# A change to a kernel

A Trainium2 kernel in Tile for eight cores. Each change is traced through the code before it is run; then its result is given, and at the end why.

## The inputs

From the reference program:

~~~python
kernel_name = 'mk_seq_preln_d1_jaxref_r8_77fbf1'
_drawn_inputs = setup_float32
def setup_float32(seed: int=0):
    np.random.seed(seed)
    _w = jnp.asarray
    def _L0_attn_setup():
        import jax, jax.numpy as jnp
        import numpy as np
        N_HEADS = 16
        key = jax.random.key(0)
        ks = jax.random.split(key, 9)
        B, S, D = (2, 256, 256)
        s = 0.02
        return {'X': jax.random.normal(ks[0], (B, S, D), jnp.float32), 'Wq': jax.random.normal(ks[1], (D, D), jnp.float32) * s, 'bq': jax.random.normal(ks[2], (D,), jnp.float32) * s, 'Wk': jax.random.normal(ks[3], (D, D), jnp.float32) * s, 'bk': jax.random.normal(ks[4], (D,), jnp.float32) * s, 'Wv': jax.random.normal(ks[5], (D, D), jnp.float32) * s, 'bv': jax.random.normal(ks[6], (D,), jnp.float32) * s, 'Wo': jax.random.normal(ks[7], (D, D), jnp.float32) * s, 'bo': jax.random.normal(ks[8], (D,), jnp.float32) * s}
    _L0_attn_in = _L0_attn_setup()
    def _L0_ffn_setup():
        import jax, jax.numpy as jnp
        import numpy as np
        K_TOP = 2
        key = jax.random.key(0)
        k0, k1, k2 = jax.random.split(key, 3)
        B, S, D, E, F = (4, 256, 256, 8, 256)
        x = jax.random.normal(k0, (B, S, D), dtype=jnp.float32)
        Wr = jax.random.normal(k1, (D, E), dtype=jnp.float32) * 0.02
        We = jax.random.normal(k2, (E, D, F), dtype=jnp.float32) * 0.02
        be = jnp.zeros((E, F), dtype=jnp.float32)
        return {'x': x, 'Wr': Wr, 'We': We, 'be': be}
    _L0_ffn_in = _L0_ffn_setup()
    _d = {'L0_attn_X': _L0_attn_in['X'], 'L0_attn_Wq': _L0_attn_in['Wq'], 'L0_attn_bq': _L0_attn_in['bq'], 'L0_attn_Wk': _L0_attn_in['Wk'], 'L0_attn_bk': _L0_attn_in['bk'], 'L0_attn_Wv': _L0_attn_in['Wv'], 'L0_attn_bv': _L0_attn_in['bv'], 'L0_attn_Wo': _L0_attn_in['Wo'], 'L0_attn_bo': _L0_attn_in['bo'], 'L0_ffn_Wr': _L0_ffn_in['Wr'], 'L0_ffn_We': _L0_ffn_in['We'], 'L0_ffn_be': _L0_ffn_in['be']}
    _x0 = _d['L0_attn_X']
    _d['L0_attn_X'] = jax.random.normal(jax.random.fold_in(jax.random.key(0), 1), (1, 2048, 256), dtype=_x0.dtype)
    del _x0
    return _d
def setup_float32(seed=0):
    import zlib
    import numpy as np
    out = dict(_drawn_inputs(seed))
    spreads = {'L0_ffn_be': (0.0, 0.1)}
    factors = {'L0_attn_Wq': 8.0,
     'L0_attn_bq': 8.0,
     'L0_attn_Wk': 8.0,
     'L0_attn_bk': 8.0,
     'L0_attn_Wv': 4.347,
     'L0_attn_bv': 2.722}
    for name, (base, spread) in spreads.items():
        noise = np.random.default_rng([zlib.crc32(name.encode()), seed]).standard_normal(out[name].shape)
        drawn = base * np.exp(spread * noise) if base else spread * noise
        out[name] = jnp.asarray(drawn.astype(out[name].dtype))
    for name, factor in factors.items():
        out[name] = (out[name] * factor).astype(out[name].dtype)
    return out
def setup_inputs():
    return {k: jnp.asarray(v).astype(jnp.bfloat16) for k, v in setup_float32(0).items()}
~~~

## The kernel

This version passes the check below.

~~~python
import math
from concourse import bass, mybir
from concourse.libnrt import CoreAddress, get_dma_mask_from_physical, logical_to_physical_core_id
F32 = mybir.dt.float32
BF16 = mybir.dt.bfloat16
F16 = mybir.dt.float16
I32 = mybir.dt.int32
ACT = mybir.ActivationFunctionType
ALU = mybir.AluOpType
S, D, H, DH, E = 2048, 256, 16, 16, 8
P = 128
EPS = 1e-5
NEG = -1.0e9
SHIFT = 45.0
DEN_LO, DEN_HI = 1.2e-32, 1.0e33
SAFE = P
def input_shard_spec():
    return {}
def kernel(tc, ins, outs):
    nc = tc.nc
    X = ins["L0_attn_X"][0]
    out = outs[0]
    Wq, Wk, Wv, Wo = (ins["L0_attn_W" + n][:] for n in "qkvo")
    bq, bv, bo = (ins["L0_attn_b" + n][:] for n in "qvo")
    Wr, We, be = (ins["L0_ffn_" + n][:] for n in ("Wr", "We", "be"))
    with (
        tc.sbuf_pool(name="const", bufs=1) as cp,
        tc.sbuf_pool(name="work", bufs=2) as wp,
        tc.psum_pool(name="sc", bufs=2) as scp,
        tc.psum_pool(name="oa", bufs=1) as oap,
        tc.psum_pool(name="wk", bufs=2) as wkp,
    ):
        with tc.manual_schedule():
            body(tc, nc, X, out, (Wq, Wk, Wv, Wo), (bq, bv, bo), (Wr, We, be), cp, wp, scp, oap, wkp)
def body(tc, nc, X, out, attn_w, attn_b, ffn, cp, wp, scp, oap, wkp):
    Wq, Wk, Wv, Wo = attn_w
    bq, bv, bo = attn_b
    Wr, We, be = ffn
    V, A, G, T, SP = nc.vector, nc.scalar, nc.gpsimd, nc.tensor, nc.sync
    A.preload_act_table_set("natural_log_exp_and_others")
    xq = [cp.tile([P, D], BF16, name=f"xq{t}") for t in range(2)]
    xk = [cp.tile([P, 4, D], BF16, name=f"xk{q}") for q in range(4)]
    w_sb = {n: cp.tile([P, 2, D], BF16, name=f"w{n}") for n in "qkvo"}
    bqc = cp.tile([P, 2], BF16, name="bqc")
    bvb = cp.tile([P, D], BF16, name="bvb")
    bo_z = cp.tile([P, D], BF16, name="bo_z")
    wr_sb = cp.tile([P, 2, E], BF16, name="wr_sb")
    we_sb = cp.tile([P, 2, E, D], BF16, name="we_sb")
    be_sb = cp.tile([E, D], BF16, name="be_sb")
    Xk = X.rearrange("(q j p) d -> q p j d", q=4, p=P)
    Xq = X.rearrange("(t p c) d -> c t p d", t=2, c=8)
    def wsrc(w):
        return w.rearrange("(a p) d -> p a d", p=P)
    A.dma_start(out=w_sb["q"][:], in_=wsrc(Wq))
    A.dma_start(out=xk[0][:, 0, :], in_=Xk[0][:, 0, :])
    A.dma_start(out=w_sb["k"][:], in_=wsrc(Wk))
    pid = SP.partition_id()
    SP.dma_start(out=xq[0][:], in_=Xq[bass.ds(pid, 1)][0, 0])
    SP.dma_start(out=bqc[:], in_=bq.rearrange("(a p) -> p a", p=P))
    SP.dma_start(out=xk[0][:, 1:4, :], in_=Xk[0][:, 1:4, :])
    SP.dma_start(out=w_sb["v"][:], in_=wsrc(Wv))
    SP.dma_start(out=xq[1][:], in_=Xq[bass.ds(pid, 1)][0, 1])
    SP.dma_start(out=bvb[:], in_=bv.partition_broadcast(P))
    SP.dma_start(out=xk[1][:], in_=Xk[1])
    SP.dma_start(out=w_sb["o"][:], in_=wsrc(Wo))
    SP.dma_start(out=xk[2][:], in_=Xk[2])
    SP.dma_start(out=xk[3][:], in_=Xk[3])
    SP.dma_start(out=wr_sb[:], in_=Wr.rearrange("(a p) e -> p a e", p=P))
    SP.dma_start(out=be_sb[:], in_=be)
    for a in range(2):
        SP.dma_start(out=we_sb[:, a], in_=We.rearrange("e (a p) f -> a p e f", p=P)[a])
    warm = cp.tile([P, 512], BF16, name="warm")
    G.memset(warm[:], 0.0)
    identf = cp.tile([P, P], F16, name="identf")
    identb = cp.tile([P, P], BF16, name="identb")
    for t in (identb, identf):
        G.memset(t[:], 0.0)
        G.affine_select(out=t[:], in_=t[:], compare_op=ALU.not_equal, fill=1.0, base=0,
                        pattern=[[-1, P]], channel_multiplier=1)
    epst = cp.tile([P, 1], F32, name="epst")
    G.memset(epst[:], EPS)
    hsel = cp.tile([P, 4, 1], F32, name="hsel")
    G.memset(hsel[:], 1.0)
    for half in range(2):
        sl = slice(64 * half, 64 * half + 64)
        G.affine_select(out=hsel[sl], in_=hsel[sl], compare_op=ALU.is_ge, fill=0.0, base=0,
                        pattern=[[-16, 4], [0, 1]], channel_multiplier=1)
        G.affine_select(out=hsel[sl], in_=hsel[sl], compare_op=ALU.is_ge, fill=0.0, base=15,
                        pattern=[[16, 4], [0, 1]], channel_multiplier=-1)
    bqf = cp.tile([P, 2], F32, name="bqf")
    W0 = P + 8
    mt = cp.tile([P, W0], F32, name="mt")
    kind = cp.tile([P, P], BF16, name="kind")
    qind = cp.tile([P, 4, 16], BF16, name="qind")
    G.memset(mt[:], 0.0)
    G.memset(qind[:], 0.0)
    for half in range(2):
        sl = slice(64 * half, 64 * half + 64)
        G.affine_select(out=mt[sl], in_=mt[sl], compare_op=ALU.is_ge, fill=NEG, base=7,
                        pattern=[[-1, W0]], channel_multiplier=8)
        G.affine_select(out=qind[sl], in_=qind[sl], compare_op=ALU.not_equal, fill=1.0, base=0,
                        pattern=[[0, 4], [-1, 16]], channel_multiplier=1)
    gpid = G.partition_id()
    G.tensor_copy(out=kind[:], in_=mt[:, bass.ds(7 - gpid, P)])
    G.tensor_copy(out=bqf[:], in_=bqc[:])
    vp = [cp.tile([P, 4, H, 32], BF16, name=f"vp{q}") for q in range(4)]
    iota8 = cp.tile([P, E], F32, name="iota8")
    row0 = cp.tile([P, P], BF16, name="row0")
    ones = cp.tile([P, 1], F16, name="ones")
    G.memset(ones[:], 1.0)
    ok = [cp.tile([P, 4, 4, 1], F16, name=f"ok{t}") for t in range(2)]
    flag = [cp.tile([1, 1], I32, name=f"flag{t}") for t in range(2)]
    wT = {n: cp.tile([P, 2, D], BF16, name=f"wT{n}") for n in "qkvo"}
    def transpose_w(n, eng, early=False):
        if early:
            ps = scp.tile([P, 2, 2, D], BF16, name="sc")[:, 0]
        else:
            ps = wkp.tile([P, 2, D], BF16, name="wk")[:]
        for a in range(2):
            for b in range(2):
                T.transpose(ps[:, b, a * P:(a + 1) * P], w_sb[n][:, a, b * P:(b + 1) * P], identb[:])
        evac(eng, wT[n][:], ps)
    def evac(eng, dst, src):
        if eng is A:
            A.copy(out=dst, in_=src)
        else:
            V.tensor_copy(out=dst, in_=src)
    def stats(*pairs):
        sts = [wp.tile([P, 6], F32, name="st1", bufs=8) for _ in pairs]
        for st, (_, src) in zip(sts, pairs):
            V.bn_stats(out=st[:], in_=src)
        for st, (dst, _) in zip(sts, pairs):
            V.bn_aggr(out=dst, in_=st[:])
    class Norm:
        def __init__(self, n, name):
            self.mv = cp.tile([P, n, 2], F32, name="mv" + name)
            self.r = cp.tile([P, n], F32, name="r" + name)
            self.nm = cp.tile([P, n], F32, name="n" + name)
        def nmr(self):
            G.tensor_tensor(out=self.nm[:], in0=self.mv[:, :, 0], in1=self.r[:], op=ALU.mult)
            G.tensor_scalar(out=self.nm[:], in0=self.nm[:], scalar1=-1.0, scalar2=None, op0=ALU.mult)
        def rstd(self):
            A.activation(self.r[:], self.mv[:, :, 1], ACT.Ln, bias=epst[:, 0:1])
            A.activation(self.r[:], self.r[:], ACT.Exp, scale=-0.5)
        def apply(self, eng, i, dst, src):
            if eng is G:
                G.tensor_scalar(out=dst, in0=src, scalar1=self.r[:, i:i + 1], scalar2=self.nm[:, i:i + 1],
                                op0=ALU.mult, op1=ALU.add)
            else:
                eng.tensor_scalar(out=dst, in0=src, scalar1=self.mv[:, i, 0:1], scalar2=self.r[:, i:i + 1],
                                  op0=ALU.subtract, op1=ALU.mult)
    n_first = Norm(2, "f")
    n_k1 = Norm(1, "k01")
    n_k0 = Norm(2, "k0")
    n_q1 = Norm(1, "q1")
    n_k = {q: Norm(4, f"k{q}") for q in (1, 2, 3)}
    xqh = [cp.tile([P, D], F16, name=f"xqh{t}") for t in range(2)]
    xqT = [cp.tile([P, 2, P], F16, name=f"xqT{t}") for t in range(2)]
    qz = [[cp.tile([P, 4, P], F16, name=f"qz{t}{ch}") for ch in range(2)] for t in range(2)]
    def q_T(t):
        ps = wkp.tile([P, 2, P], F16, name="wk")
        for b in range(2):
            T.transpose(ps[:, b, :], xqh[t][:, b * P:(b + 1) * P], identf[:])
        V.tensor_copy(out=xqT[t][:], in_=ps[:])
    def q_proj(t):
        ps = wkp.tile([P, 2, 1, P], F32, name="wk")
        for ch in range(2):
            for b in range(2):
                T.matmul(ps[:, ch, 0, :], lhsT=wT["q"][:, b, ch * P:(ch + 1) * P], rhs=xqT[t][:, b, :],
                         start=(b == 0), stop=(b == 1))
        return ps
    def q_pad(t, ch, ps):
        V.scalar_tensor_tensor(
            out=qz[t][ch][:], in0=ps[:, ch].to_broadcast([P, 4, P]), scalar=bqf[:, ch:ch + 1],
            in1=hsel[:].to_broadcast([P, 4, P]), op0=ALU.add, op1=ALU.mult)
    xh = [[cp.tile([P, D], F16, name=f"xh{j}") for j in range(4 * q, 4 * q + 4)] for q in range(4)]
    xT = [cp.tile([P, 2, 4 * P], F16, name=f"xT{q}") for q in range(4)]
    kT = [cp.tile([P, 2, 4 * P], F16, name=f"kT{q}") for q in range(4)]
    def key_T(q, lo, hi, eng=V):
        n = hi - lo
        ps = wkp.tile([P, 2, n * P], F16, name="wk")
        for i in range(n):
            for b in range(2):
                T.transpose(ps[:, b, i * P:(i + 1) * P], xh[q][lo + i][:, b * P:(b + 1) * P], identf[:])
        evac(eng, xT[q][:, :, lo * P:hi * P], ps[:])
    def key_k(q, ch, lo=0, hi=4, eng=V):
        chs = [ch] if ch is not None else [0, 1]
        n = hi - lo
        ps = wkp.tile([P, len(chs), n * P], F32, name="wk")
        for i, c in enumerate(chs):
            for b in range(2):
                T.matmul(ps[:, i], lhsT=wT["k"][:, b, c * P:(c + 1) * P], rhs=xT[q][:, b, lo * P:hi * P],
                         start=(b == 0), stop=(b == 1))
        evac(eng, kT[q][:, chs[0]:chs[-1] + 1, lo * P:hi * P], ps[:])
    def key_v(q, lo, hi):
        n = hi - lo
        ps = wkp.tile([P, n, H, DH], F32, name="wk")
        for i in range(n):
            for b in range(2):
                T.matmul(ps[:, i], lhsT=xT[q][:, b, (lo + i) * P:(lo + i + 1) * P], rhs=wT["v"][:, b, :],
                         start=(b == 0), stop=(b == 1))
        V.tensor_tensor(
            out=vp[q][:, lo:hi, :, 0:16], in0=ps[:],
            in1=bvb[:].rearrange("p (o h d) -> p o h d", o=1, d=DH).to_broadcast([P, n, H, DH]), op=ALU.add)
    def key_stats(q, lo=0, hi=4):
        stats(*[(n_k[q].mv[:, i, :], xk[q][:, i, :]) for i in range(lo, hi)])
    def key_norm(q):
        n_k[q].rstd()
        n_k[q].nmr()
        for i in range(4):
            n_k[q].apply(G, i, xh[q][i][:], xk[q][:, i, :])
    spin_ps = []
    def spin(n, width=512):
        ps = spin_ps[-1]
        for _ in range(n):
            T.matmul(ps[:, 0:width], lhsT=warm[:, 0:P], rhs=warm[:, 0:width], start=True, stop=True,
                     skip_group_check=True)
    spin_ps.append(oap.tile([P, 4, P], F32, name="oacc1")[:].rearrange("p a b -> p (a b)"))
    spin(5)
    stats((n_first.mv[:, 1, :], xk[0][:, 0, :]))
    transpose_w("q", A, True)
    transpose_w("k", A, True)
    stats((n_first.mv[:, 0, :], xq[0][:]))
    n_first.rstd()
    stats((n_k1.mv[:, 0, :], xk[0][:, 1, :]))
    n_k1.rstd()
    spin(2)
    n_first.apply(V, 0, xqh[0][:], xq[0][:])
    n_first.apply(V, 1, xh[0][0][:], xk[0][:, 0, :])
    n_k1.nmr()
    n_k1.apply(G, 0, xh[0][1][:], xk[0][:, 1, :])
    q_T(0)
    key_T(0, 0, 1, A)
    stats((n_k0.mv[:, 0, :], xk[0][:, 2, :]))
    spin(2)
    ps_q = q_proj(0)
    q_pad(0, 0, ps_q)
    key_k(0, None, 0, 1, A)
    key_T(0, 1, 2, A)
    spin(2)
    G.memset(vp[0][:, :, :, 16:32], 1.0)
    G.memset(bo_z[:], 0.0)
    G.memset(row0[:], 0.0)
    G.memset(row0[0:1, :], 1.0)
    SP.dma_start(out=bo_z[0:1, :], in_=bo.unsqueeze(0))
    for q in range(1, 4):
        G.memset(vp[q][:, :, :, 16:32], 1.0)
    mine = [cp.tile([P, D], BF16, name=f"mine{t}") for t in range(2)]
    every = [cp.tile([P, 7, D], BF16, name=f"every{t}") for t in range(2)]
    for t in range(2):
        G.memset(every[t][:], 0.0)
    ov = out[0].rearrange("(t p c) d -> t p c d", t=2, c=8)
    coll = tc.collective(replica_groups=[list(range(8))], shared_outs=[e[:] for e in every], sems=2)
    cc = coll.__enter__()
    def send(t):
        for arm in tc.SwitchCoreId([mybir.EngineType.Pool], n=128):
            rank = arm.logical % 8
            base = arm.logical - rank
            dst = logical_to_physical_core_id(base, arm.node_id_4)
            if rank:
                peer = CoreAddress.from_physical(dst)
                cc.remote_dma(
                    every[t][:, rank - 1, :], mine[t][:], remote_sem=cc.sems[t], pid=peer.pnc,
                    routing_id=peer.rid, dma_engine_mask=get_dma_mask_from_physical(arm.pa.phys, dst))
            else:
                cc.wait_entry_barrier(synchronizes=[every[t][:]])
                inc = 0
                for r in range(1, 8):
                    src = logical_to_physical_core_id(base + r, arm.node_id_4)
                    inc += get_dma_mask_from_physical(src, dst).bit_count()
                cc.wait_inc(cc.sems[t], inc, acquire=[every[t][:]])
    oacc = [oap.tile([P, 4, P], F32, name=f"oacc{t}") for t in range(2)]
    def head_of(g, m):
        return (g // 2) * 8 + 2 * m + (g % 2)
    def one(t, j):
        w = P - max(16 * j - P * t, 0)
        return [(t, j, w, (0, 1))] if w <= 64 else [(t, j, w, (0,)), (t, j, w, (1,))]
    def mix(*blocks):
        return [u for b in blocks for u in b]
    units = mix(*[one(0, j) for j in range(4)], *[one(1, j) for j in range(3)])
    for j, half in zip((4, 5, 6, 7), one(1, 3) + one(1, 4)):
        units += one(0, j) + [half]
    units += mix(*[one(1, j) for j in range(5, 10)])
    for j, half in zip((12, 13), one(1, 10)):
        units += one(1, j) + [half]
    units += mix(*[one(1, j) for j in (11, 14, 15)])
    n_u = len(units)
    ptiles = {}
    def scores(u):
        t, j, w, chs = units[u]
        q, jj = divmod(j, 4)
        diag = j >= 8 * t
        ps = scp.tile([P, 2, 512], F32, name="sc")
        for ci, ch in enumerate(chs):
            for rt in range(2):
                rows = slice(64 * rt, 64 * rt + 64)
                o = ps[:, rt, ci * 4 * w:(ci + 1) * 4 * w].rearrange("p (a w) -> p a w", w=w)
                T.matmul(o, lhsT=kT[q][rows, ch, jj * P:(jj + 1) * P], rhs=qz[t][ch][rows, :, P - w:P],
                         start=(ci == 0), stop=not diag, skip_group_check=True)
                if diag:
                    T.matmul(o[:, :, 0:16], lhsT=kind[rows, :], rhs=qind[rows, :, :],
                             start=False, stop=True, skip_group_check=True)
        units_ps[u] = ps
        if u >= 2:
            exps(u)
    units_ps = {}
    def exps(u):
        t, j, w, chs = units[u]
        ps = units_ps.pop(u)
        n = len(chs)
        pt = wp.tile([P, 2, 4 * n * w], BF16, name="pt", bufs=6)
        A.activation(pt[:], ps[:, :, 0:4 * n * w], ACT.Exp, scale=0.25, bias=-SHIFT)
        ptiles[u] = pt
    started = set()
    def pv(u):
        t, j, w, chs = units[u]
        q, jj = divmod(j, 4)
        pt = ptiles.pop(u)
        for ci, ch in enumerate(chs):
            for gi in range(2):
                for m in range(4):
                    rt, a = m // 2, 2 * (m % 2) + gi
                    key = (t, m)
                    lo = ci * 4 * w + a * w
                    T.matmul(oacc[t][32 * m:32 * m + 32, 2 * ch + gi, P - w:P],
                             lhsT=vp[q][:, jj, head_of(2 * ch + gi, m), :], rhs=pt[:, rt, lo:lo + w],
                             start=key not in started, stop=True, skip_group_check=True)
                    started.add(key)
    class Tail:
        def __init__(self, t, tag=""):
            self.t = t
            self.tag = tag
            mk = lambda shape, dt, name: cp.tile(shape, dt, name=f"{name}_{t}{tag}")
            self.oT = mk([P, 2, P], BF16, "oT")
            self.x2 = mk([P, D], F32, "x2")
            self.mv = mk([P, 2], F32, "mv")
            self.rs = mk([P, 1], F32, "rs")
            self.sd = mk([P, 1], F32, "sd")
            self.lnv = mk([P, 1], F32, "lnv")
            self.x2c = mk([P, D], F16, "x2c")
            self.x2T = mk([P, 2, P], F16, "x2T")
            self.mx = mk([P, 8], F32, "mx")
            self.sub = mk([P, E + 6], F32, "sub")
            self.top = mk([P, 8], F32, "top")
            self.rep = mk([P, E + 6], F32, "rep")
            G.memset(self.sub[:, E:E + 6], 1.0)
            G.memset(self.top[:, 2:8], 1.0)
            self.el = mk([P, E], F32, "el")
            self.num = mk([P, E], F32, "num")
            self.numS = mk([P, E], F16, "numS")
            self.den = mk([P, 1], F32, "den")
            self.rd = mk([P, 1], F32, "rd")
            self.gT = mk([E, P], F16, "gT")
        def norm(self, b0, b1, tr=None):
            t, n = self.t, b1 - b0
            given = tr is not None
            if not given:
                tr = cp.tile([P, 4, n, 32], F32, name=f"tr{t}{b0}")
            rec = cp.tile([P, 4, n, 1], F32, name=f"rec{t}{b0}{self.tag}")
            on = cp.tile([P, 2, n, 2, 16], BF16, name=f"on{t}{b0}{self.tag}")
            if given:
                pass
            elif n == 4:
                V.transpose(out=tr[:].rearrange("p g b r -> p (g b r)"),
                            in_=oacc[t][:].rearrange("p g q -> p (g q)"))
            else:
                V.transpose(out=tr[:].rearrange("p g b r -> p g (b r)"), in_=oacc[t][:, :, 32 * b0:32 * b1])
            V.reciprocal(out=rec[:], in_=tr[:, :, :, 16:17])
            self.tr = tr
            for gp in range(2):
                V.tensor_tensor(
                    out=on[:, gp].rearrange("p b g d -> p g b d"), in0=tr[:, 2 * gp:2 * gp + 2, :, 0:16],
                    in1=rec[:, 2 * gp:2 * gp + 2].to_broadcast([P, 2, n, 16]), op=ALU.mult)
            if n == 4:
                V.transpose(out=self.oT[:].rearrange("p g q -> p (g q)"),
                            in_=on[:].rearrange("p h b g d -> p (h b g d)"))
            else:
                V.transpose(out=self.oT[:, :, 32 * b0:32 * b1], in_=on[:].rearrange("p h b g d -> p h (b g d)"))
        def check(self, b0, b1):
            den = self.tr[:, :, :, 16:17]
            dst = ok[self.t][:, :, b0:b1]
            V.scalar_tensor_tensor(out=dst, in0=den, scalar=DEN_HI, in1=den, op0=ALU.min, op1=ALU.is_equal)
            V.scalar_tensor_tensor(out=dst, in0=den, scalar=DEN_LO, in1=dst, op0=ALU.is_ge, op1=ALU.mult)
        def pre_out(self, pool, name):
            self.psa_t = pool.tile([P, 4, P], F32, name=name)
            self.psa = self.psa_t[:].rearrange("p a b -> p (a b)")[:, 0:D]
            T.matmul(self.psa, lhsT=identb[:], rhs=xq[self.t][:], start=True, stop=False)
            T.matmul(self.psa, lhsT=row0[:], rhs=bo_z[:], start=False, stop=False)
        def proj(self):
            for gp in range(2):
                T.matmul(self.psa, lhsT=self.oT[:, gp, :], rhs=wT["o"][:, gp, :], start=False, stop=(gp == 1))
        def center(self, keep):
            src = self.psa
            stats((self.mv[:], src))
            V.tensor_scalar(out=self.x2c[:], in0=src, scalar1=self.mv[:, 0:1], scalar2=None, op0=ALU.subtract)
            if keep:
                self.keep()
        def keep(self):
            V.tensor_copy(out=self.x2[:], in_=self.psa)
        def rstd(self):
            A.activation(self.lnv[:], self.mv[:, 1:2], ACT.Ln, bias=epst[:, 0:1])
            A.activation(self.rs[:], self.lnv[:], ACT.Exp, scale=-0.5)
            A.activation(self.sd[:], self.lnv[:], ACT.Exp, scale=0.5)
        def xpose(self):
            ps = wkp.tile([P, 2, P], F16, name="wk")
            for b in range(2):
                T.transpose(ps[:, b, :], self.x2c[:, b * P:(b + 1) * P], identf[:])
            V.tensor_copy(out=self.x2T[:], in_=ps[:])
        def logits(self):
            self.psl = wkp.tile([P, E], F32, name="wk")
            for b in range(2):
                T.matmul(self.psl[:], lhsT=self.x2T[:, b, :], rhs=wr_sb[:, b, :],
                         start=(b == 0), stop=(b == 1))
        def route_a(self):
            V.max(out=self.mx[:], in_=self.psl[:])
            V.tensor_scalar(out=self.sub[:, 0:E], in0=self.psl[:], scalar1=self.mx[:, 0:1], scalar2=None,
                            op0=ALU.subtract)
            V.tensor_scalar(out=self.top[:, 0:2], in0=self.mx[:, 0:2], scalar1=self.mx[:, 0:1], scalar2=None,
                            op0=ALU.subtract)
            V.match_replace(out=self.rep[:], in_to_replace=self.top[:], in_values=self.sub[:], imm_value=2.0)
        def route_b(self):
            A.activation(self.el[:], self.sub[:, 0:E], ACT.Exp, scale=self.rs[:, 0:1])
        def route_c(self):
            V.scalar_tensor_tensor(out=self.num[:], in0=self.rep[:, 0:E], scalar=2.0, in1=self.el[:],
                                   op0=ALU.is_equal, op1=ALU.mult)
            G.tensor_tensor(out=self.numS[:], in0=self.num[:], in1=self.sd[:].to_broadcast([P, E]), op=ALU.mult)
        def route_d(self):
            V.tensor_reduce(out=self.den[:], in_=self.num[:], op=ALU.add, axis=mybir.AxisListType.X)
            V.reciprocal(out=self.rd[:], in_=self.den[:])
            V.tensor_tensor(out=self.rd[:], in0=self.rd[:], in1=self.rs[:], op=ALU.mult)
        def gate_T(self, eng=V):
            ps = wkp.tile([E, P], F16, name="wk")
            T.transpose(ps[:], self.numS[:], identf[:])
            evac(eng, self.gT[:], ps[:])
        def expert_mm(self, ep, ps):
            for b in range(2):
                T.matmul(ps, lhsT=self.x2T[:, b, :],
                         rhs=we_sb[:, b, 2 * ep:2 * ep + 2, :].rearrange("p e f -> p (e f)"),
                         start=(b == 0), stop=(b == 1))
        def bias_mm(self, ps, start=True):
            T.matmul(ps, lhsT=self.gT[:], rhs=be_sb[:], start=start, stop=True)
    tails = [Tail(0), Tail(1)]
    t0, t1 = tails
    def proj_of(tl):
        tl.pre_out(wkp, "wk")
        tl.proj()
        tl.center(True)
    def logits_of(tl):
        tl.logits()
        tl.route_a()
    def gates_of(tl):
        tl.route_b()
        tl.route_c()
        tl.route_d()
    def bias_of(tl):
        ps = wkp.tile([P, D], F32, name="wk")
        tl.bias_mm(ps[:])
        if tl.t and tl.tag:
            V.tensor_tensor(out=gsum[0], in0=ps[:], in1=tl.acc[:], op=ALU.add)
            V.tensor_copy(out=t1.rd[:], in_=tl.rd[:])
            V.tensor_copy(out=t1.x2[:], in_=tl.x2[:])
            return
        nxt = wp.tile([P, D], F32, name="acc")
        V.tensor_tensor(out=nxt[:], in0=ps[:], in1=tl.acc[:], op=ALU.add)
        V.scalar_tensor_tensor(out=mine[tl.t][:], in0=nxt[:], scalar=tl.rd[:, 0:1], in1=tl.x2[:],
                               op0=ALU.mult, op1=ALU.add)
    def expert_of(tl, ep):
        ps = wkp.tile([P, 2, D], F32, name="wk")
        tl.expert_mm(ep, ps[:].rearrange("p e f -> p (e f)"))
        for k in range(2):
            e = 2 * ep + k
            nxt = wp.tile([P, D], F32, name="acc")
            if e == 0:
                V.tensor_scalar(out=nxt[:], in0=ps[:, k, :], scalar1=tl.num[:, 0:1], scalar2=None, op0=ALU.mult)
            else:
                V.scalar_tensor_tensor(out=nxt[:], in0=ps[:, k, :], scalar=tl.num[:, e:e + 1], in1=tl.acc[:],
                                       op0=ALU.mult, op1=ALU.add)
            tl.acc = nxt
    def guard(t):
        ps = wkp.tile([1, 16], F32, name="wk")
        T.matmul(ps[:], lhsT=ones[:], rhs=ok[t][:].rearrange("p g b o -> p (g b o)"), start=True, stop=True)
        V.tensor_reduce(out=flag[t][:], in_=ps[:], op=ALU.min, axis=mybir.AxisListType.X)
    def exact(t):
        with tc.sbuf_pool(name=f"exact{t}", bufs=1) as xp:
            exact_body(t, xp)
    def exact_body(t, xp):
        wide = (t + 1) * 1024
        mtx = xp.tile([P, wide + 8], F32, name=f"mtx{t}")
        mask = xp.tile([P, wide], F32, name=f"mask{t}")
        G.memset(mtx[:], 0.0)
        G.affine_select(out=mtx[:], in_=mtx[:], compare_op=ALU.is_ge, fill=NEG, base=7 + 1024 * t,
                        pattern=[[-1, wide + 8]], channel_multiplier=8)
        G.tensor_copy(out=mask[:], in_=mtx[:, bass.ds(7 - gpid, wide)])
        qa = xp.tile([P, 2, 4, P], F16, name=f"qa{t}")
        for ch in range(2):
            G.tensor_copy(out=qa[:, ch], in_=qz[t][ch][:])
        tr = cp.tile([P, 4, 4, 32], F32, name=f"trx{t}")
        with tc.For_i(0, 2) as ch:
            with tc.For_i(0, 2) as gi:
                qs = xp.tile([P, 2, 1, P], F16, name=f"qs{t}")
                ks = xp.tile([P, 1, wide], F16, name=f"ks{t}")
                vs = xp.tile([P, wide // P, 1, 4, 1, 32], BF16, name=f"vs{t}")
                for i in range(2):
                    G.tensor_copy(out=qs[:, i], in_=qa[:, bass.ds(ch, 1), bass.ds(2 * i + gi, 1), :])
                for i in range(wide // 512):
                    G.tensor_copy(out=ks[:, :, 512 * i:512 * i + 512], in_=kT[i][:, bass.ds(ch, 1), :])
                    G.tensor_copy(
                        out=vs[:, 4 * i:4 * i + 4],
                        in_=vp[i][:].rearrange("p j (h m l) d -> p j h m l d", h=2, m=4)[
                            :, :, bass.ds(ch, 1), :, bass.ds(gi, 1), :])
                acc = oap.tile([P, 4, P], F32, name="oacc0")
                for m in range(4):
                    rt = m // 2
                    rows = slice(64 * rt, 64 * rt + 64)
                    sx = xp.tile([P, wide], F32, name=f"sx{t}")
                    for i in range(t + 1):
                        ps = scp.tile([P, 2, 512], F32, name="sc")
                        for k in range(2):
                            T.matmul(ps[:, k], lhsT=qs[rows, m % 2, 0, :],
                                     rhs=ks[rows, 0, 512 * (2 * i + k):512 * (2 * i + k + 1)], start=True, stop=True)
                        V.tensor_tensor(
                            out=sx[:, 1024 * i:1024 * i + 1024], in0=ps[:].rearrange("p a b -> p (a b)"),
                            in1=mask[:, 1024 * i:1024 * i + 1024], op=ALU.add)
                    top = xp.tile([P, 1], F32, name="topx")
                    V.tensor_reduce(out=top[:], in_=sx[:], op=ALU.max, axis=mybir.AxisListType.X)
                    V.tensor_scalar(out=top[:], in0=top[:], scalar1=-0.25, scalar2=None, op0=ALU.mult)
                    px = xp.tile([P, wide], BF16, name=f"px{t}")
                    A.activation(px[:], sx[:], ACT.Exp, scale=0.25, bias=top[:, 0:1])
                    for i in range(wide // 512):
                        ps = wkp.tile([P, 4, P], BF16, name="wk")
                        for k in range(4):
                            T.transpose(ps[:, k], px[:, 512 * i + P * k:512 * i + P * k + P], identb[:])
                        pT = xp.tile([P, 4, P], BF16, name="pTx")
                        V.tensor_copy(out=pT[:], in_=ps[:])
                        for k in range(4):
                            T.matmul(acc[32 * m:32 * m + 32, 0, :],
                                     lhsT=vs[:, 4 * i + k, 0, m, 0, :], rhs=pT[:, k],
                                     start=(i == 0 and k == 0), stop=True, skip_group_check=True)
                V.transpose(out=tr[:, bass.ds(2 * ch + gi, 1)].rearrange("p g b r -> p (g b r)"), in_=acc[:, 0, :])
        tl = Tail(t, "x")
        tl.norm(0, 4, tr)
        proj_of(tl)
        tl.rstd()
        tl.xpose()
        logits_of(tl)
        gates_of(tl)
        for ep in range(4):
            expert_of(tl, ep)
        tl.gate_T()
        bias_of(tl)
    five = (mybir.EngineType.SP, mybir.EngineType.PE, mybir.EngineType.DVE, mybir.EngineType.Activation, mybir.EngineType.Pool)
    safe_of = {}
    gsum = []
    def load_flag(t):
        safe_of[t] = nc.values_load(flag[t][:], engines=five, min_val=0, max_val=P)
    def fallback(t):
        safe = safe_of[t]
        with tc.If(safe >= SAFE, preferred_fallthrough_block=False) as is_safe:
            pass
        with is_safe.Else():
            exact(t)
    bg = {}
    def at(p, f, *a):
        bg.setdefault(p, []).append((f, a))
    def q1_proj():
        ps = q_proj(1)
        q_pad(1, 0, ps)
        q_pad(1, 1, ps)
    def q1_norm():
        n_q1.rstd()
        n_q1.apply(V, 0, xqh[1][:], xq[1][:])
    def quad_T(q):
        key_T(q, 0, 2)
        key_T(q, 2, 4)
    def t0_mid():
        t0.xpose()
        quad_T(3)
        logits_of(t0)
    for p, steps in {
        0: [(stats, (n_q1.mv[:, 0, :], xq[1][:])), (q1_norm,), (key_stats, 1, 0, 2)],
        1: [(q_T, 1), (key_v, 0, 2, 4), (key_stats, 1, 2, 4)],
        2: [(q1_proj,), (key_norm, 1)],
        3: [(transpose_w, "o", V), (quad_T, 1)],
        4: [(key_k, 1, 0), (key_stats, 2)],
        5: [(key_k, 1, 1), (key_norm, 2)],
        6: [(key_v, 1, 0, 2), (key_T, 2, 0, 2)],
        7: [(key_v, 1, 2, 4), (key_T, 2, 2, 4)],
        8: [(key_k, 2, 0), (key_stats, 3)],
        9: [(key_k, 2, 1), (key_norm, 3)],
        10: [(key_v, 2, 0, 2), (t0.norm, 0, 4), (t0.check, 0, 4)],
        11: [(key_v, 2, 2, 4), (proj_of, t0)],
        12: [(t0.rstd,), (t0_mid,)],
        13: [(key_k, 3, 0), (gates_of, t0), (expert_of, t0, 0)],
        14: [(key_k, 3, 1), (guard, 0)],
        15: [(key_v, 3, 0, 2), (expert_of, t0, 1)],
        16: [(key_v, 3, 2, 4), (expert_of, t0, 2)],
        17: [(t0.gate_T,), (expert_of, t0, 3), (bias_of, t0), (load_flag, 0)],
        18: [(t1.norm, 0, 3), (t1.check, 0, 3)],
    }.items():
        for f, *a in steps:
            at(p, f, *a)
    scores(0)
    stats((n_k0.mv[:, 1, :], xk[0][:, 3, :]))
    n_k0.rstd()
    exps(0)
    q_pad(0, 1, ps_q)
    key_k(0, None, 1, 2)
    spin(1)
    scores(1)
    exps(1)
    for i in (2, 3):
        n_k0.apply(V, i - 2, xh[0][i][:], xk[0][:, i, :])
    transpose_w("v", V)
    key_T(0, 2, 4)
    spin(1)
    scores(2)
    key_k(0, 0, 2, 4)
    key_k(0, 1, 2, 4)
    spin(1)
    scores(3)
    key_v(0, 0, 2)
    for p in range(n_u // 2):
        for u in (2 * p + 2, 2 * p + 3):
            if 4 <= u < n_u:
                scores(u)
        for u in ((), (0, 1), (2, 3), (4, 5), (6, 7, 8, 9))[p] if p < 5 else (2 * p, 2 * p + 1):
            pv(u)
        for f, a in bg.pop(p, []):
            f(*a)
    t1.norm(3, 4)
    fallback(0)
    t1.pre_out(oap, "oacc0")
    send(0)
    SP.dma_start(out=ov[0][:, 0:1], in_=mine[0][:].rearrange("p (o d) -> p o d", o=1))
    SP.dma_start(out=ov[0][:, 1:8], in_=every[0][:])
    spin_ps.append(wkp.tile([P, 512], F32, name="wk")[:])
    spin(6)
    t1.proj()
    t1.center(True)
    t1.check(3, 4)
    spin(3)
    t1.rstd()
    t1.xpose()
    t1.logits()
    pse = []
    for half in range(2):
        ps = scp.tile([P, 2, 512], F32, name="sc")
        pse.append(ps[:].rearrange("p a (e f) -> p (a e) f", f=D))
        for k in range(2):
            t1.expert_mm(2 * half + k, ps[:, k])
    guard(1)
    t1.route_a()
    t1.route_b()
    t1.route_c()
    gsum.append(oap.tile([P, 4, P], F32, name="oacc1")[:].rearrange("p a b -> p (a b)")[:, 0:D])
    tmp = [cp.tile([P, D], BF16, name=f"tmp{e}") for e in range(E)]
    t1.gate_T(A)
    t1.bias_mm(gsum[0])
    load_flag(1)
    for e in range(4):
        V.tensor_scalar(out=tmp[e][:], in0=pse[0][:, e, :], scalar1=t1.num[:, e:e + 1], scalar2=None,
                        op0=ALU.mult)
        A.activation(tmp[4 + e][:], pse[1][:, e, :], ACT.Copy, scale=t1.num[:, 4 + e:5 + e])
        for k in (e, 4 + e):
            T.matmul(gsum[0], lhsT=identb[:], rhs=tmp[k][:], start=False, stop=(k == 7), skip_group_check=True)
    t1.route_d()
    fallback(1)
    V.scalar_tensor_tensor(out=mine[1][:], in0=gsum[0], scalar=t1.rd[:, 0:1], in1=t1.x2[:],
                           op0=ALU.mult, op1=ALU.add)
    send(1)
    coll.__exit__(None, None, None)
    SP.dma_start(out=ov[1][:, 0:1], in_=mine[1][:].rearrange("p (o d) -> p o d", o=1))
    SP.dma_start(out=ov[1][:, 1:8], in_=every[1][:])
~~~

## The check

Each version is built for the chip and then run in the instruction-level simulator with its race detector on. The run must end, and the outputs must be finite and agree with the reference within bounds. A version can fail by a data race, a semaphore race, a deadlock, NaN or inf, wrong values, a read of memory that it has not written, or a refusal by the build. The simulator fills memory that was never written with NaN and refuses most reads of bytes that still belong to an earlier tile. Tile gives a tile its slot at its first write; tiles of one tag take their slots in the order in which the code first writes them, while other ready work may be reordered; a deadlock over slots is found when the kernel is built. The race detector takes semaphore waits and drains, with what follows from them, as order. Queue order serves between TensorE's matmuls and transposes, except in the row-tile case below; on another engine it does not order a compute instruction's write after an earlier compute instruction's read, whatever the distance. It also counts as data races, when nothing orders them, two engines on one PSUM bank and 32-partition quadrant, reads included; two matmuls from different row tiles of one tiling mode into one bank and quadrant; and two Pool instructions in which different Q7 cores both read or both write the same 16 partitions, the cores being counted from each operand's start partition. A wait on an engine's compute instruction covers its earlier compute instructions. Most reads of SBUF or PSUM bytes last written under another tensor's name are refused, padding included.

## Change 1, to the kernel above

~~~diff
--- before.py
+++ after.py
@@ -78,11 +78,14 @@
         G.affine_select(out=t[:], in_=t[:], compare_op=ALU.not_equal, fill=1.0, base=0,
                         pattern=[[-1, P]], channel_multiplier=1)
     epst = cp.tile([P, 1], F32, name="epst")
-    G.memset(epst[:], EPS)
+    mhalf = cp.tile([P, 1], F32, name="mhalf")
+    half = cp.tile([P, 1], F32, name="half")
+    for tile, value in ((epst, EPS), (mhalf, -0.5), (half, 0.5)):
+        G.memset(tile[:], value)
     hsel = cp.tile([P, 4, 1], F32, name="hsel")
     G.memset(hsel[:], 1.0)
-    for half in range(2):
-        sl = slice(64 * half, 64 * half + 64)
+    for h in range(2):
+        sl = slice(64 * h, 64 * h + 64)
         G.affine_select(out=hsel[sl], in_=hsel[sl], compare_op=ALU.is_ge, fill=0.0, base=0,
                         pattern=[[-16, 4], [0, 1]], channel_multiplier=1)
         G.affine_select(out=hsel[sl], in_=hsel[sl], compare_op=ALU.is_ge, fill=0.0, base=15,
@@ -94,8 +97,8 @@
     qind = cp.tile([P, 4, 16], BF16, name="qind")
     G.memset(mt[:], 0.0)
     G.memset(qind[:], 0.0)
-    for half in range(2):
-        sl = slice(64 * half, 64 * half + 64)
+    for h in range(2):
+        sl = slice(64 * h, 64 * h + 64)
         G.affine_select(out=mt[sl], in_=mt[sl], compare_op=ALU.is_ge, fill=NEG, base=7,
                         pattern=[[-1, W0]], channel_multiplier=8)
         G.affine_select(out=qind[sl], in_=qind[sl], compare_op=ALU.not_equal, fill=1.0, base=0,
@@ -139,9 +142,14 @@
         def nmr(self):
             G.tensor_tensor(out=self.nm[:], in0=self.mv[:, :, 0], in1=self.r[:], op=ALU.mult)
             G.tensor_scalar(out=self.nm[:], in0=self.nm[:], scalar1=-1.0, scalar2=None, op0=ALU.mult)
-        def rstd(self):
-            A.activation(self.r[:], self.mv[:, :, 1], ACT.Ln, bias=epst[:, 0:1])
-            A.activation(self.r[:], self.r[:], ACT.Exp, scale=-0.5)
+        def rstd(self, eng=G):
+            if eng is G:
+                n = self.mv.shape[1]
+                G.tensor_scalar(out=self.r[:], in0=self.mv[:, :, 1], scalar1=EPS, scalar2=None, op0=ALU.add)
+                G.tensor_tensor(out=self.r[:], in0=self.r[:], in1=mhalf[:].to_broadcast([P, n]), op=ALU.pow)
+            else:
+                A.activation(self.r[:], self.mv[:, :, 1], ACT.Ln, bias=epst[:, 0:1])
+                A.activation(self.r[:], self.r[:], ACT.Exp, scale=-0.5)
         def apply(self, eng, i, dst, src):
             if eng is G:
                 G.tensor_scalar(out=dst, in0=src, scalar1=self.r[:, i:i + 1], scalar2=self.nm[:, i:i + 1],
@@ -205,7 +213,7 @@
     def key_stats(q, lo=0, hi=4):
         stats(*[(n_k[q].mv[:, i, :], xk[q][:, i, :]) for i in range(lo, hi)])
     def key_norm(q):
-        n_k[q].rstd()
+        n_k[q].rstd(G)
         n_k[q].nmr()
         for i in range(4):
             n_k[q].apply(G, i, xh[q][i][:], xk[q][:, i, :])
@@ -221,9 +229,9 @@
     transpose_w("q", A, True)
     transpose_w("k", A, True)
     stats((n_first.mv[:, 0, :], xq[0][:]))
-    n_first.rstd()
+    n_first.rstd(A)
     stats((n_k1.mv[:, 0, :], xk[0][:, 1, :]))
-    n_k1.rstd()
+    n_k1.rstd(A)
     spin(2)
     n_first.apply(V, 0, xqh[0][:], xq[0][:])
     n_first.apply(V, 1, xh[0][0][:], xk[0][:, 0, :])
@@ -278,11 +286,11 @@
     def mix(*blocks):
         return [u for b in blocks for u in b]
     units = mix(*[one(0, j) for j in range(4)], *[one(1, j) for j in range(3)])
-    for j, half in zip((4, 5, 6, 7), one(1, 3) + one(1, 4)):
-        units += one(0, j) + [half]
+    for j, u in zip((4, 5, 6, 7), one(1, 3) + one(1, 4)):
+        units += one(0, j) + [u]
     units += mix(*[one(1, j) for j in range(5, 10)])
-    for j, half in zip((12, 13), one(1, 10)):
-        units += one(1, j) + [half]
+    for j, u in zip((12, 13), one(1, 10)):
+        units += one(1, j) + [u]
     units += mix(*[one(1, j) for j in (11, 14, 15)])
     n_u = len(units)
     ptiles = {}
@@ -336,7 +344,7 @@
             self.mv = mk([P, 2], F32, "mv")
             self.rs = mk([P, 1], F32, "rs")
             self.sd = mk([P, 1], F32, "sd")
-            self.lnv = mk([P, 1], F32, "lnv")
+            self.ve = mk([P, 1], F32, "ve")
             self.x2c = mk([P, D], F16, "x2c")
             self.x2T = mk([P, 2, P], F16, "x2T")
             self.mx = mk([P, 8], F32, "mx")
@@ -398,9 +406,9 @@
         def keep(self):
             V.tensor_copy(out=self.x2[:], in_=self.psa)
         def rstd(self):
-            A.activation(self.lnv[:], self.mv[:, 1:2], ACT.Ln, bias=epst[:, 0:1])
-            A.activation(self.rs[:], self.lnv[:], ACT.Exp, scale=-0.5)
-            A.activation(self.sd[:], self.lnv[:], ACT.Exp, scale=0.5)
+            G.tensor_scalar(out=self.ve[:], in0=self.mv[:, 1:2], scalar1=EPS, scalar2=None, op0=ALU.add)
+            for out, power in ((self.rs, mhalf), (self.sd, half)):
+                G.tensor_tensor(out=out[:], in0=self.ve[:], in1=power[:], op=ALU.pow)
         def xpose(self):
             ps = wkp.tile([P, 2, P], F16, name="wk")
             for b in range(2):
@@ -508,7 +516,7 @@
                         out=vs[:, 4 * i:4 * i + 4],
                         in_=vp[i][:].rearrange("p j (h m l) d -> p j h m l d", h=2, m=4)[
                             :, :, bass.ds(ch, 1), :, bass.ds(gi, 1), :])
-                acc = oap.tile([P, 4, P], F32, name="oacc0")
+                acc = oap.tile([P, 4, P], F32, name=f"oacc{1 - t}")
                 for m in range(4):
                     rt = m // 2
                     rows = slice(64 * rt, 64 * rt + 64)
@@ -627,14 +635,15 @@
             pv(u)
         for f, a in bg.pop(p, []):
             f(*a)
+    t1.pre_out(oap, "oacc0")
+    spin_ps.append(wkp.tile([P, 512], F32, name="wk")[:])
     t1.norm(3, 4)
+    spin(4)
     fallback(0)
-    t1.pre_out(oap, "oacc0")
     send(0)
     SP.dma_start(out=ov[0][:, 0:1], in_=mine[0][:].rearrange("p (o d) -> p o d", o=1))
     SP.dma_start(out=ov[0][:, 1:8], in_=every[0][:])
-    spin_ps.append(wkp.tile([P, 512], F32, name="wk")[:])
-    spin(6)
+    spin(1)
     t1.proj()
     t1.center(True)
     t1.check(3, 4)
@@ -643,11 +652,11 @@
     t1.xpose()
     t1.logits()
     pse = []
-    for half in range(2):
+    for h in range(2):
         ps = scp.tile([P, 2, 512], F32, name="sc")
         pse.append(ps[:].rearrange("p a (e f) -> p (a e) f", f=D))
         for k in range(2):
-            t1.expert_mm(2 * half + k, ps[:, k])
+            t1.expert_mm(2 * h + k, ps[:, k])
     guard(1)
     t1.route_a()
     t1.route_b()
~~~

### Trace

1. The diff in order.
 - Constants: `mhalf` and `half` join `epst`, [P,1] F32, each written by `G.memset`.
 - The `hsel` and `mt`/`qind` loops: variable renamed to `h`.
 - `Norm.rstd` gains `eng=G`, with `ALU.pow` on Pool; `n_first` and `n_k1` pass `A`.
 - The `units` loops: `half` renamed to `u`.
 - `Tail`: `lnv` becomes `ve`; `rs` and `sd` come from Pool.
 - `exact_body`: `acc` takes tag `oacc{1 - t}`.
 - Tail end: `t1.pre_out` and the spin tile move ahead of `t1.norm(3, 4)` and `fallback(0)`; spins become 4 and 1.
 - The `pse` loop: renamed to `h`.

2. Names. Does anything rebind `half` before `Tail.rstd` uses it? The former loops over `half` were `hsel`, `mt`, two in `units` and `pse`. All five are renamed, and their bodies use `h`, `[u]` and `2 * h + k`. `H` is a separate module name. The later `u` loops assign `u` before using it, and `mix` has its own comprehension scope. So `half` is still the tile when the closures run. `lnv` has no remaining reader.

3. Shapes in `Norm.rstd`. `mv` is [P, n, 2], so `self.mv.shape[1]` is n. `mv[:, :, 1]` is [P,n], `r` is [P,n], and `mhalf[:].to_broadcast([P, n])` matches. That broadcast form already serves in `self.sd[:].to_broadcast([P, E])`, also on Pool. In `Tail.rstd` all operands are [P,1]. Everything is F32 in SBUF, so Pool's lack of PSUM access is not touched. The Trainium skill does not list which ALU ops Pool accepts, so `ALU.pow` in a Pool `tensor_tensor` is a residual risk. Numerically, var + 1e-5 is positive; its powers -0.5 and 0.5 are what Ln followed by Exp gave.

4. Are the inputs written before they are read? `mhalf` and `half` are memset over all 128 partitions before any norm. `n_k0.rstd()` follows stats for index 0 (before `q_proj(0)`) and index 1 (just before it). `n_q1.rstd()` follows its stats in p=0. `key_norm(1)` at p=2 follows `key_stats` 0-2 (p=0) and 2-4 (p=1); `key_norm(2)` and `key_norm(3)` follow stats one position earlier. `ve` is written before both pows.

5. Pool hazards. `r` is written by the add, then read and overwritten by the pow. The page on the GPSIMD engine warns that consecutive Pool instructions are no barrier between Q7 cores. Here each operand starts at partition 0 and covers P, so core k works on its own 16 partitions in both. The read-after-write and the crossings V→G (`mv`), G→V (`r`), G→A (`rs` in `route_b`) and G→G (`sd` in `route_c`) are on tiles whose accesses Tile tracks and fences. No raw semaphore is involved.

6. Can Pool's queue now close a cycle? For `n_k0.rstd()`, earlier Pool work includes memsets, `affine_select`s and `tensor_copy`s, `n_k1.nmr` and `n_k1.apply`, then the `Tail` memsets; none waits on V work queued later. V's `n_k0.apply` waits for Pool, and Pool waits only for V's earlier stats. At p=0, `q1_norm` is alike.
 The hard case is `t1.rstd`, queued after `send(0)`. On rank 0 Pool sits in `cc.wait_inc(cc.sems[0], ...)` until seven peers send. The peers' `send(0)` needs their `mine[0]`, ready from p=17, which does not depend on rank 0's `t1`. Rank 0's V can finish `t1.center` meanwhile. `route_c` already placed a `t1` instruction on Pool past this wait. The result is delay only.

7. `t1.pre_out(oap, "oacc0")` before the fallback. Is `oacc[0]` finished? Unit counts: t=0 gives 2·4 + 4 = 12, t=1 gives 2·12 + 4 = 28, in all 40, so p runs 0 to 19. The first 14 units are 8 of t=0 and 6 of t=1; units 14, 16, 18 and 20 are t=0 with j=4..7. The last t=0 unit, 20, is consumed at p=10, and `t0.norm(0, 4)` in that step is the last reader of `oacc[0]`. By the end of p=19 the slot can be released. `xq[1]`, `identb`, `row0` and `bo_z` were written long before.

8. The group in `psa` now stays open over `fallback(0)`. `pre_out` starts it on the `oacc0` bank and `t1.proj()` continues with `start=False`. What could clear its has-written bits? The PSUM page says a starting matmul clears its whole bank over the written quadrants. Matmuls in between go to `wk` (spin) and, in the exact branch, `sc`, `wk` and `acc`. With t=0 `acc` is now `oacc1`, so the `oacc0` bank is untouched. Banks: `sc` 4, `oa` 2, `wk` 2, total 8, all separate.

9. Is `oacc1` free for `exact(0)`? `oacc[1]` is last read by `V.transpose` in `t1.norm(3, 4)`, which stays before `fallback(0)`. `t1.check(3, 4)` reads `self.tr`, SBUF. `gsum` takes `oacc1` after the branch. For t=1 the tag is `oacc0`, as before; `psa` is last read by `t1.keep()` within `t1.center(True)`, before `fallback(1)`. Meanwhile `gsum` keeps `oacc1`, which `exact(1)` does not claim.

10. The spin tile holds one of two `wk` slots from `spin(4)` across `fallback(0)` to `spin(3)`. Does the exact branch need two? Its `wk` tiles come one at a time: transposes then the copy to `pT`; `psa` until `keep`; `xpose`; `psl` until `route_a`; each expert `ps`; `gate_T`; `bias_of`. Each is released by V work that needs nothing from the next tile. One slot suffices if slots come from a free pool and not strict rotation. That is likely: `ps_q = q_proj(0)` stays live to `q_pad(0, 1, ps_q)` while `key_k(0, None, 0, 1, A)` and `key_T(0, 1, 2, A)` take two further `wk` tiles, where strict rotation over two buffers would make `key_T(0, 1, 2, A)` wait for `q_pad(0, 1, ps_q)`.

11. Spin itself: every write is TensorE to its own bank, reads are of `warm`, nothing reads the result, and queue order serves between these matmuls. `spin_ps[-1]` is the new tile before `spin(4)`; the older `oacc1` handle is not used again. After `spin(3)`, `xpose` and `logits` take slots as they did.

12. Space grows by two [P,1] tiles; `ve` replaces `lnv`. The activation set still holds Ln and Exp for the two norms on A.

13. Weighing. No race, cycle or unwritten read was found. The riskiest new access is `psa` held open in `oacc0` across the branch, closed by `acc = oap.tile([P, 4, P], F32, name=f"oacc{1 - t}")` with `t1.norm(3, 4)` ahead of it. What remains is the build's acceptance of `ALU.pow` on Pool. The forecast is a pass.

Verdict before the run: it passes the check (chance of passing: 88 in 100).

### Result

The version deadlocked.

~~~text
concourse.bass_interp.DeadlockException: Deadlock detected!
Tile wk_1460 (needed by I-1401, BassTileConditionalBlock from kernel.py::566) is waiting for a slot of tag 'wk' (without tag= or offset=, a tile's tag is its name) of pool 'wk' (bufs=2); only 1 of that tag's slots is held (by wk_1388), but this control-flow block can't start until as many are free as its body uses.
If the tiles on a line above must be live at the same time, raise bufs= for their tag or give some of them another tag.
Core 0, ins I-1672, BassTileSwitchBlock from kernel.py::264 deadlocked waiting for instruction I-1670, InstTensorScalarPtr from kernel.py::473 to complete in instruction I-1672
Core 0, ins I-1672, BassTileSwitchBlock from kernel.py::264 deadlocked waiting for instruction I-1401, BassTileConditionalBlock from kernel.py::566 to start in instruction I-1672
Core 0, ins I-1817, InstDMACopy from kernel.py::644 deadlocked waiting for instruction I-1670, InstTensorScalarPtr from kernel.py::473 to complete in instruction I-1817
Core 0, ins I-1817, InstDMACopy from kernel.py::644 deadlocked waiting for instruction I-1401, BassTileConditionalBlock from kernel.py::566 to start in instruction I-1817
Core 0, ins I-1818, InstDMACopy from kernel.py::645 deadlocked waiting for instruction I-1800, InstRemoteWaitInc from kernel.py::279 to complete in instruction I-1818
Core 0, ins I-1818, InstDMACopy from kernel.py::645 deadlocked waiting for instruction I-1775, InstRemoteWaitInc from kernel.py::279 to complete in instruction I-1818
Core 0, ins I-1818, InstDMACopy from concourse/kerne
~~~

## Trying a fix

The message says that block I-1401, likely the first fallback's `tc.If` (kernel.py::566), cannot start until as many `wk` slots are free as its body uses. The pool has `bufs=2`, the body's tile is wk_1460, and wk_1388 holds one slot. The change moved `spin_ps.append(wkp.tile([P, 512], F32, name="wk")[:])` ahead of `fallback(0)`, yet `spin(1)` and `spin(3)` behind it write that same tile, so its release comes after the block, which waits for it. The lines for I-1672, I-1817 and I-1818 are followers; the text is cut after them. Step 10 counted the tiles live at one moment, but the block needs its slots free at entry. A repair can end this tile's use before the block: a fresh tile behind it keeps both the early spins and `bufs=2`. `psa` holds only `oacc0`, and `exact(0)` asks for `oacc1`.

~~~diff
--- before.py
+++ after.py
@@ -644,4 +644,5 @@
     SP.dma_start(out=ov[0][:, 0:1], in_=mine[0][:].rearrange("p (o d) -> p o d", o=1))
     SP.dma_start(out=ov[0][:, 1:8], in_=every[0][:])
+    spin_ps.append(wkp.tile([P, 512], F32, name="wk")[:])
     spin(1)
     t1.proj()
~~~

The early tile is last written by `spin(4)`, so both `wk` slots can be free when the first block starts. The second tile spans only `spin(1)` to `spin(3)`, where the unchanged kernel also held one, and is gone before `fallback(1)`. PSUM stays at 8 banks. Left over are faults that the deadlock may have hidden: `ALU.pow` on Pool, and the `psa` group open in `oacc0` across the block. Neither shows a conflict in the code, so a pass is likely. Chance of passing: 87 in 100.

The patched version passed the check.

The pass confirms the slot cause, and that the build accepts `ALU.pow` on Pool. The patch cures the fault: `spin(1)` and `spin(3)` write a fresh tile, while the early spins, `pre_out` and the Pool powers all stay. It gives up no part of the change, and the code shows no second place to mend. The run does not show whether either `Else` body was executed, and the patched version was not run on a chip.

## Why change 1 failed

The rule is the message's own: a control-flow block "can't start until as many are free as its body uses". The slots are counted at the block's entry, as one demand for the whole body, whatever it holds at each moment. Before the change no `wk` tile was in use on both sides of `fallback(0)`, because the spin tile was allocated only after it.

On a chip. The build stops while the instructions are being ordered, so no program exists and nothing reaches a chip.

The trace in hindsight. Step 10 went wrong. It found the right tile and the right span, "one of two `wk` slots from `spin(4)` across `fallback(0)` to `spin(3)`", then closed with "One slot suffices if slots come from a free pool". That weighs the body tile by tile, as straight-line code. The evidence offered, `ps_q = q_proj(0)` living across two other `wk` tiles, lies outside any branch and shows nothing about how a block acquires its slots. That a block is admitted as a unit was not considered.

Step 6 is also false where Pool "sits in `cc.wait_inc(cc.sems[0], ...)`". By default that call only declares a count and holds no engine, so no delay of `t1.rstd` comes from it. Its "ready from p=17" is false as well: the `Else` body's `bias_of` can rewrite `mine[0]`, so `send(0)` must wait for `fallback(0)`.

The counts hold: step 7's 40 units and step 8's eight banks. Step 3's doubt about `ALU.pow` on Pool was settled by the passing run.

To carry over. When a change makes a tile live across a Tile `If`, count the slots of its tag that stay free at the block's start. The slots are counted at entry for the whole body, so a body that could run on one slot at a time may still be refused.
